# A change to a kernel

A Trainium2 kernel in Tile for eight cores. Each change is traced through the code before it is run; then its result is given, and at the end why.

## The inputs

From the reference program:

~~~python
kernel_name = 'mk_adaln_d1_jaxref_r4_70e246'
_drawn_inputs = setup_float32
def setup_float32(seed: int=0):
    np.random.seed(seed)
    _w = jnp.asarray
    def _L0_attn_setup():
        import jax, jax.numpy as jnp
        import numpy as np
        N_HEADS = 16
        D_MODEL = 256
        SEQ_LEN = 512
        BATCH = 4
        key = jax.random.key(0)
        k1, k2, k3 = jax.random.split(key, 3)
        std = 1.0 / np.sqrt(D_MODEL)
        x = jax.random.normal(k1, (BATCH, SEQ_LEN, D_MODEL), dtype=jnp.float32)
        w_qkv = std * jax.random.normal(k2, (D_MODEL, 3 * D_MODEL), dtype=jnp.float32)
        w_o = std * jax.random.normal(k3, (D_MODEL, D_MODEL), dtype=jnp.float32)
        return {'x': x, 'w_qkv': w_qkv, 'w_o': w_o}
    _L0_attn_in = _L0_attn_setup()
    def _L0_ffn_setup():
        import jax, jax.numpy as jnp
        import numpy as np
        N_EXPERTS = 8
        TOP_K = 2
        D_MODEL = 256
        HIDDEN = 1024
        ROUTED_H = 256
        BATCH, SEQ = (2, 1024)
        key = jax.random.key(0)
        ks = jax.random.split(key, 8)
        std = 0.02
        return {'x': jax.random.normal(ks[0], (BATCH, SEQ, D_MODEL), dtype=jnp.float32), 'w12': std * jax.random.normal(ks[1], (N_EXPERTS, 2 * ROUTED_H, D_MODEL), dtype=jnp.float32), 'w3': std * jax.random.normal(ks[2], (N_EXPERTS, D_MODEL, ROUTED_H), dtype=jnp.float32), 'shared_w1': std * jax.random.normal(ks[3], (HIDDEN, D_MODEL), dtype=jnp.float32), 'shared_w2': std * jax.random.normal(ks[4], (HIDDEN, D_MODEL), dtype=jnp.float32), 'shared_w3': std * jax.random.normal(ks[5], (D_MODEL, HIDDEN), dtype=jnp.float32), 'router_w': std * jax.random.normal(ks[6], (N_EXPERTS, D_MODEL), dtype=jnp.float32), 'expert_bias': jnp.zeros((N_EXPERTS,), dtype=jnp.float32)}
    _L0_ffn_in = _L0_ffn_setup()
    _L0_c = _w((lambda *s: np.random.randn(*s).astype(np.float32) * 0.05)(8, 256))
    _L0_wmod = _w((lambda *s: np.random.randn(*s).astype(np.float32) * 0.05)(256, 6 * 256) * 256 ** (-0.5))
    _d = {'L0_attn_x': _L0_attn_in['x'], 'L0_attn_w_qkv': _L0_attn_in['w_qkv'], 'L0_attn_w_o': _L0_attn_in['w_o'], 'L0_ffn_w12': _L0_ffn_in['w12'], 'L0_ffn_w3': _L0_ffn_in['w3'], 'L0_ffn_shared_w1': _L0_ffn_in['shared_w1'], 'L0_ffn_shared_w2': _L0_ffn_in['shared_w2'], 'L0_ffn_shared_w3': _L0_ffn_in['shared_w3'], 'L0_ffn_router_w': _L0_ffn_in['router_w'], 'L0_ffn_expert_bias': _L0_ffn_in['expert_bias'], 'L0_c': _L0_c, 'L0_wmod': _L0_wmod}
    _x0 = _d['L0_attn_x']
    _d['L0_attn_x'] = jax.random.normal(jax.random.fold_in(jax.random.key(0), 1), (8, 1024, 256), dtype=_x0.dtype)
    del _x0
    return _d
def setup_float32(seed=0):
    import zlib
    import numpy as np
    out = dict(_drawn_inputs(seed))
    spreads = {'L0_ffn_expert_bias': (0.0, 0.8)}
    factors = {'L0_ffn_w12': 8.0,
     'L0_ffn_w3': 8.0,
     'L0_ffn_shared_w1': 6.794,
     'L0_ffn_shared_w2': 6.728,
     'L0_ffn_shared_w3': 6.709,
     'L0_ffn_router_w': 8.0}
    for name, (base, spread) in spreads.items():
        noise = np.random.default_rng([zlib.crc32(name.encode()), seed]).standard_normal(out[name].shape)
        drawn = base * np.exp(spread * noise) if base else spread * noise
        out[name] = jnp.asarray(drawn.astype(out[name].dtype))
    for name, factor in factors.items():
        out[name] = (out[name] * factor).astype(out[name].dtype)
    return out
def setup_inputs():
    return {k: jnp.asarray(v).astype(jnp.bfloat16) for k, v in setup_float32(0).items()}
~~~

## The kernel

This version passes the check below. Lines that stand in the diff are not repeated here, as marked.

~~~python
from concourse import mybir
import concourse.bass as bass
BF = mybir.dt.bfloat16
F32 = mybir.dt.float32
U32 = mybir.dt.uint32
ALU = mybir.AluOpType
AF = mybir.ActivationFunctionType
AX = mybir.AxisListType
CORES = ("core_a", "core_b", "hbm")
W = 2304
def input_shard_spec():
    return {
        "L0_attn_x": (CORES, None, None),
        "L0_c": (CORES, None),
        "L0_ffn_w12": (CORES, None, None),
        "L0_ffn_w3": (CORES, None, None),
        "L0_ffn_shared_w1": (CORES, None),
        "L0_ffn_shared_w2": (CORES, None),
        "L0_ffn_shared_w3": (None, CORES),
    }
def kernel(tc, ins, outs):
    nc = tc.nc
    out = outs[0]
    x_d = ins["L0_attn_x"]
    c_d = ins["L0_c"]
    wqkv_d, wo_d = ins["L0_attn_w_qkv"], ins["L0_attn_w_o"]
    w12_d, w3_d = ins["L0_ffn_w12"], ins["L0_ffn_w3"]
    s1_d, s2_d, s3_d = ins["L0_ffn_shared_w1"], ins["L0_ffn_shared_w2"], ins["L0_ffn_shared_w3"]
    rw_d, eb_d, wmod_d = ins["L0_ffn_router_w"], ins["L0_ffn_expert_bias"], ins["L0_wmod"]
    V, S, G, T = nc.vector, nc.scalar, nc.gpsimd, nc.tensor
    ALLC = [list(range(8))]
# ... lines 32 to 88 stand in the diff
        x1 = cp.tile([128, 8, 256], F32, name="x1")
        h2T = cp.tile([128, 2, 1024], BF, name="h2T")
        modc = cp.tile([128, 8], F32, name="modc")
        gabs = cp.tile([128, 512], F32, name="gabs")
# ... lines 93 to 304 stand in the diff
                    src = h2T[:, q % 2, 256 * b + 128 * u:256 * b + 128 * u + 128] if q < 2 else h2l[:, q % 2, 128 * u:128 * u + 128]
                    T.matmul(pl[:, u, :], src, rwT[:, q % 2, :], start=(q == 0), stop=(q == 3))
            sc8 = wp.tile([128, 2, 8], F32, name="sc8")
            S.activation(sc8[:], pl[:], AF.Tanh, scale=0.5)
            V.tensor_scalar(out=sc8[:], in0=sc8[:], scalar1=0.5, scalar2=0.5, op0=ALU.mult, op1=ALU.add)
            bi = wp.tile([128, 2, 8], F32, name="bi")
            V.tensor_tensor(out=bi[:], in0=sc8[:], in1=eb[:, None, :].to_broadcast([128, 2, 8]), op=ALU.add)
            mx = wp.tile([128, 2, 8], F32, name="mx")
            ix = wp.tile([128, 2, 8], U32, name="ix")
            for u in range(2):
                V.max_with_indices(out_max=mx[:, u, :], out_indices=ix[:, u, :], in_=bi[:, u, :])
            ixf = wp.tile([128, 2, 2], F32, name="ixf")
            V.tensor_copy(ixf[:], ix[:, :, 0:2])
            m0 = wp.tile([128, 2, 8], F32, name="m0")
            m1 = wp.tile([128, 2, 8], F32, name="m1")
            V.tensor_tensor(out=m0[:], in0=iota8[:], in1=ixf[:, :, 0:1].to_broadcast([128, 2, 8]), op=ALU.is_equal)
            V.tensor_tensor(out=m1[:], in0=iota8[:], in1=ixf[:, :, 1:2].to_broadcast([128, 2, 8]), op=ALU.is_equal)
# ... lines 322 to 412 stand in the diff
~~~

## The check

Each version is built for the chip and then run in the instruction-level simulator with its race detector on. The run must end, and the outputs must be finite and agree with the reference within bounds. A version can fail by a data race, a semaphore race, a deadlock, NaN or inf, wrong values, a read of memory that it has not written, or a refusal by the build. The simulator fills memory that was never written with NaN and refuses most reads of bytes that still belong to an earlier tile. Tile gives a tile its slot at its first write; tiles of one tag take their slots in the order in which the code first writes them, while other ready work may be reordered; a deadlock over slots is found when the kernel is built.

## Change 1, to the kernel above

~~~diff
--- before.py
+++ after.py
@@ -32,57 +32,51 @@
     with tc.sbuf_pool(name="const", bufs=1) as cp, tc.sbuf_pool(name="work", bufs=3) as wp, \
             tc.sbuf_pool(name="pt", bufs=6) as ptp, tc.sbuf_pool(name="hb", bufs=3) as hbp, \
             tc.tile_pool(name="dram", bufs=1, space=bass.MemoryType.DRAM) as dp, \
-            tc.psum_pool(name="ps_sc", bufs=2) as ps_sc, tc.psum_pool(name="ps_o", bufs=1) as ps_o, \
-            tc.psum_pool(name="ps_m", bufs=2) as ps_m, tc.psum_pool(name="ps_y", bufs=1) as ps_y:
+            tc.psum_pool(name="ps_sc", bufs=2) as ps_sc, tc.psum_pool(name="ps_o", bufs=2) as ps_o, \
+            tc.psum_pool(name="ps_m", bufs=2) as ps_m, \
+            tc.manual_schedule(engines={mybir.EngineType.PE, mybir.EngineType.Activation}):
         x_sb = cp.tile([128, 8, 256], BF, name="x_sb")
         xv = x_d[0, :, :].rearrange("(t p) d -> p t d", p=128)
-        nc.sync.dma_start(out=x_sb[:, 0:4, :], in_=xv[:, 0:4, :])
         cT = cp.tile([128, 2], BF, name="cT")
+        wmod = cp.tile([128, 2, 1536], BF, name="wmod")
+        wmv = wmod_d[:, :].rearrange("(k p) n -> p k n", p=128)
+        wqkv = cp.tile([128, 2, 16, 48], BF, name="wqkv")
+        wn = cp.tile([128, 4, 256], BF, name="wn")
+        wn3 = cp.tile([128, 2, 256], BF, name="wn3")
+        ws1 = cp.tile([128, 256], BF, name="ws1")
+        ws2 = cp.tile([128, 256], BF, name="ws2")
+        ws3 = cp.tile([128, 2, 128], BF, name="ws3")
+        rw = cp.tile([8, 256], BF, name="rw")
+        eb = cp.tile([128, 8], BF, name="eb")
+        wo = cp.tile([128, 2, 256], BF, name="wo")
+        nc.sync.dma_start(out=x_sb[:, 0:2, :], in_=xv[:, 0:2, :])
         nc.scalar.dma_start(out=cT[:], in_=c_d[0, :].rearrange("(k p) -> p k", p=128))
-        nc.sync.dma_start(out=x_sb[:, 4:8, :], in_=xv[:, 4:8, :])
-        wmod = cp.tile([128, 2, 1536], BF, name="wmod")
-        nc.scalar.dma_start(out=wmod[:], in_=wmod_d[:, :].rearrange("(k p) n -> p k n", p=128))
-        wqkv = cp.tile([128, 2, 16, 48], BF, name="wqkv")
+        nc.sync.dma_start(out=x_sb[:, 2:8, :], in_=xv[:, 2:8, :])
+        nc.scalar.dma_start(out=wmod[:, :, 0:512], in_=wmv[:, :, 0:512])
         nc.sync.dma_start(out=wqkv[:], in_=wqkv_d[:, :].rearrange("(k p) (h c) -> p k h c", p=128, h=16))
-        wn = cp.tile([128, 4, 256], BF, name="wn")
-        nc.scalar.dma_start(out=wn[:], in_=w12_d[0, :, :].rearrange("(a p) d -> p a d", p=128))
-        wn3 = cp.tile([128, 2, 256], BF, name="wn3")
-        nc.scalar.dma_start(out=wn3[:], in_=w3_d[0, :, :].rearrange("(a p) d -> p a d", p=128))
-        ws1 = cp.tile([128, 256], BF, name="ws1")
+        nc.sync.dma_start(out=wn[:], in_=w12_d[0, :, :].rearrange("(a p) d -> p a d", p=128))
+        nc.sync.dma_start(out=wn3[:], in_=w3_d[0, :, :].rearrange("(a p) d -> p a d", p=128))
         nc.sync.dma_start(out=ws1[:], in_=s1_d[:, :])
-        ws2 = cp.tile([128, 256], BF, name="ws2")
         nc.sync.dma_start(out=ws2[:], in_=s2_d[:, :])
-        ws3 = cp.tile([128, 2, 128], BF, name="ws3")
         nc.sync.dma_start(out=ws3[:], in_=s3_d[:, :].rearrange("(a p) h -> p a h", p=128))
-        rw = cp.tile([8, 256], BF, name="rw")
+        nc.sync.dma_start(out=wmod[:, :, 512:1536], in_=wmv[:, :, 512:1536])
+        nc.sync.dma_start(out=wo[:], in_=wo_d[:, :].rearrange("(k p) n -> p k n", p=128))
         nc.sync.dma_start(out=rw[:], in_=rw_d[:, :])
-        eb = cp.tile([128, 8], BF, name="eb")
         nc.sync.dma_start(out=eb[:], in_=eb_d[:].partition_broadcast(128))
-        wo = cp.tile([128, 2, 256], BF, name="wo")
-        nc.sync.dma_start(out=wo[:], in_=wo_d[:, :].rearrange("(k p) n -> p k n", p=128))
-        zero = cp.tile([128, 128], BF, name="zero")
-        G.memset(zero[:], 0.0)
-        ident = cp.tile([128, 128], BF, name="ident")
-        G.affine_select(out=ident[:], in_=zero[:], pattern=[[-1, 128]], base=0, channel_multiplier=1,
-                        compare_op=ALU.not_equal, fill=1.0)
-        identf = cp.tile([128, 128], F32, name="identf")
-        G.tensor_copy(identf[:], ident[:])
+        warm = cp.tile([128, 512], BF, name="warm")
+        V.memset(warm[:], 0.0)
         neghalf = cp.tile([128, 2], F32, name="neghalf")
         G.memset(neghalf[:], -0.5)
-        iota8 = cp.tile([128, 2, 8], F32, name="iota8")
-        for e in range(8):
-            G.memset(iota8[:, :, e:e + 1], float(e))
-        VO = cp.tile([128, 8, 16, 17], BF, name="VO")
-        G.memset(VO[:, :, :, 16:17], 1.0)
+        ident = cp.tile([128, 128], BF, name="ident")
+        G.affine_select(out=ident[:], in_=warm[:, 0:128], pattern=[[-1, 128]], base=0, channel_multiplier=1,
+                        compare_op=ALU.not_equal, fill=1.0)
+        tload = cp.tile([128, 1], F32, name="tload")
+        S.activation(tload[:], warm[:, 0:1], AF.Exp)
+        z = cp.tile([128, 8, 256], BF, name="z")
+        hT = cp.tile([128, 2, 1024], BF, name="hT")
         wqp = cp.tile([128, 2, 16, 32], BF, name="wqp")
         wkp = cp.tile([128, 2, 16, 32], BF, name="wkp")
-        for k in range(2):
-            S.copy(wqp[:, k, :, 0:16], wqkv[:, k, :, 0:16])
-            S.mul(wqp[:, k, :, 16:32], wqkv[:, k, :, 0:16], -1.0)
-            S.copy(wkp[:, k, :, 0:16], wqkv[:, k, :, 16:32])
-            S.mul(wkp[:, k, :, 16:32], wqkv[:, k, :, 16:32], -1.0)
-        z = cp.tile([128, 8, 256], BF, name="z")
-        hT = cp.tile([128, 2, 1024], BF, name="hT")
+        VO = cp.tile([128, 8, 16, 17], BF, name="VO")
         QT = cp.tile([128, 4, 1024], BF, name="QT")
         KT = cp.tile([128, 4, 1024], BF, name="KT")
         AT = cp.tile([128, 2, 1024], BF, name="AT")
@@ -93,212 +87,238 @@
         gbc = cp.tile([128, 512], BF, name="gbc")
         wsh = cp.tile([128, W], BF, name="wsh")
         wall = cp.tile([128, 8, W], BF, name="wall")
-        mine = cp.tile([128, 8, 256], BF, name="mine")
-        every = cp.tile([128, 4, 8, 512], BF, name="every")
         gB = cp.tile([128, 8, 1024], BF, name="gB")
         g_d = dp.tile([4, 8, 256], BF, name="g_d")
+        identf = cp.tile([128, 128], F32, name="identf")
+        iota8 = cp.tile([128, 2, 8], F32, name="iota8")
+        pwm = ps_m.tile([128, 512], F32, name="pwm", tag="m")
+        for _ in range(18):
+            T.matmul(pwm[:], warm[:, 0:128], warm[:], start=True, stop=True)
         sF = cp.tile([128, 2], F32, name="sF")
         S.activation(sF[:], cT[:], AF.Exp, scale=-1.0)
+        for k in range(2):
+            S.copy(wqp[:, k, :, 0:16], wqkv[:, k, :, 0:16])
+            S.mul(wqp[:, k, :, 16:32], wqkv[:, k, :, 0:16], -1.0)
+            S.copy(wkp[:, k, :, 0:16], wqkv[:, k, :, 16:32])
+            S.mul(wkp[:, k, :, 16:32], wqkv[:, k, :, 16:32], -1.0)
         V.tensor_scalar_add(sF[:], sF[:], 1.0)
         V.reciprocal(sF[:], sF[:])
         V.tensor_tensor(out=sF[:], in0=sF[:], in1=cT[:], op=ALU.mult)
         sT = cp.tile([128, 2, 2], BF, name="sT")
         V.tensor_copy(sT[:, 0, :], sF[:])
         V.tensor_tensor(out=sT[:, 1, :], in0=sF[:], in1=sT[:, 0, :], op=ALU.subtract)
-        sB = cp.tile([128, 2, 2, 128], BF, name="sB")
-        V.tensor_copy(sB[:].rearrange("p a k n -> p (a k) n"),
-                      sT[:].rearrange("p a (k o) -> p (a k) o", o=1).to_broadcast([128, 4, 128]))
-        pm = ps_m.tile([128, 512], F32, name="pm", tag="m")
-        for i, col in enumerate([0, 128, 256, 384, 768, 896, 1024, 1152]):
-            for q in range(4):
-                T.matmul(pm[:, i:i + 1], wmod[:, q % 2, col:col + 128], sT[:, q // 2, q % 2:q % 2 + 1],
-                         start=(q == 0), stop=(q == 3))
-        V.tensor_copy(modc[:], pm[:, 0:8])
-        for i in (2, 6):
-            V.tensor_scalar_add(modc[:, i:i + 2], modc[:, i:i + 2], 1.0)
-        for tp in range(4):
+        def mod_cols(cols, base):
+            pm = ps_m.tile([128, 512], F32, name="pm", tag="m")
+            for i, col in enumerate(cols):
+                for k in range(2):
+                    T.matmul(pm[:, i:i + 1], wmod[:, k, col:col + 128], sT[:, 0, k:k + 1], start=(k == 0), stop=(k == 1))
+            V.tensor_copy(modc[:, base:base + 2], pm[:, 0:2])
+            V.tensor_scalar_add(modc[:, base + 2:base + 4], pm[:, 2:4], 1.0)
+        mod_cols([0, 128, 256, 384], 0)
+        def ln_stats(src, tp):
             mv = wp.tile([128, 2, 2], F32, name="mv")
             for u in range(2):
                 st = wp.tile([128, 6], F32, name="st")
-                V.bn_stats(out=st[:], in_=x_sb[:, 2 * tp + u, :])
+                V.bn_stats(out=st[:], in_=src[:, 2 * tp + u, :])
                 V.bn_aggr(out=mv[:, u, :], in_=st[:])
             rs = wp.tile([128, 2], F32, name="rs")
             G.tensor_scalar(out=rs[:], in0=mv[:, :, 1], scalar1=1e-5, scalar2=None, op0=ALU.add)
             G.tensor_tensor(out=rs[:], in0=rs[:], in1=neghalf[:], op=ALU.pow)
-            pt = ps_m.tile([128, 2, 256], BF, name="pt", tag="m")
+            return mv, rs
+        def ln1(tp):
+            mv, rs = ln_stats(x_sb, tp)
             for u in range(2):
                 t = 2 * tp + u
                 V.tensor_scalar(out=z[:, t, :], in0=x_sb[:, t, :], scalar1=mv[:, u, 0:1], scalar2=rs[:, u:u + 1],
                                 op0=ALU.subtract, op1=ALU.mult)
-                for k in range(2):
-                    T.transpose(pt[:, k, 128 * u:128 * u + 128], z[:, t, 128 * k:128 * k + 128], ident[:])
-            for k in range(2):
-                V.tensor_scalar(out=hT[:, k, 256 * tp:256 * tp + 256], in0=pt[:, k, :], scalar1=modc[:, 2 + k:3 + k],
+        def proj(b, first):
+            ts = slice(256 * b, 256 * b + 256)
+            pt = ps_m.tile([128, 2, 256], BF, name="pt", tag="m")
+            for u in range(2):
+                for k in range(2):
+                    T.transpose(pt[:, k, 128 * u:128 * u + 128], z[:, 2 * b + u, 128 * k:128 * k + 128], ident[:])
+            for k in range(2):
+                V.tensor_scalar(out=hT[:, k, ts], in0=pt[:, k, :], scalar1=modc[:, 2 + k:3 + k],
                                 scalar2=modc[:, k:k + 1], op0=ALU.mult, op1=ALU.add)
-        def qk_proj(g, hf, on_act):
-            for i, (wsrc, dst) in enumerate(((wqp, QT), (wkp, KT))):
-                pq = ps_m.tile([128, 512], F32, name="pq", tag="m")
-                for k in range(2):
-                    T.matmul(pq[:], wsrc[:, k, 4 * g:4 * g + 4, :].rearrange("p h c -> p (h c)"),
-                             hT[:, k, 512 * hf:512 * hf + 512], start=(k == 0), stop=(k == 1))
-                if on_act and i == 1:
-                    S.copy(dst[:, g, 512 * hf:512 * hf + 512], pq[:])
+            yield 300
+            for g in range(4):
+                pq = ps_m.tile([128, 2, 256], F32, name="pq", tag="m")
+                for i, wsrc in enumerate((wqp, wkp)):
+                    for k in range(2):
+                        T.matmul(pq[:, i, :], wsrc[:, k, 4 * g:4 * g + 4, :].rearrange("p h c -> p (h c)"),
+                                 hT[:, k, ts], start=(k == 0), stop=(k == 1))
+                V.tensor_copy(QT[:, g, ts], pq[:, 0, :])
+                if first:
+                    S.copy(KT[:, g, ts], pq[:, 1, :])
                 else:
-                    V.tensor_copy(dst[:, g, 512 * hf:512 * hf + 512], pq[:])
-        def v_proj(t, on_act):
-            pv = ps_m.tile([128, 16, 16], F32, name="pv", tag="m")
-            for k in range(2):
-                T.matmul(pv[:], hT[:, k, 128 * t:128 * t + 128], wqkv[:, k, :, 32:48], start=(k == 0), stop=(k == 1))
-            if on_act:
-                S.copy(VO[:, t, :, 0:16], pv[:])
-            else:
-                V.tensor_copy(VO[:, t, :, 0:16], pv[:])
-        for g in range(4):
-            qk_proj(g, 0, True)
-        for t in range(4):
-            v_proj(t, True)
-        blocks = []
-        for k in range(2):
-            for a in range(4):
-                blocks.append((wn[:, a, 128 * k:128 * k + 128], 512 * k + 128 * a))
-        for hc in range(2):
+                    V.tensor_copy(KT[:, g, ts], pq[:, 1, :])
+                yield 530
+                if g == 0:
+                    pv = ps_m.tile([128, 2, 16, 16], F32, name="pv", tag="m")
+                    for u in range(2):
+                        t = 2 * b + u
+                        for k in range(2):
+                            T.matmul(pv[:, u], hT[:, k, 128 * t:128 * t + 128], wqkv[:, k, :, 32:48],
+                                     start=(k == 0), stop=(k == 1))
+                    V.tensor_copy(VO[:, 2 * b:2 * b + 2, :, 0:16].rearrange("p t h c -> p (t h) c"),
+                                  pv[:].rearrange("p t h c -> p (t h) c"))
+                    yield 530
+        ln1(0)
+        G.memset(VO[:, :, :, 16:17], 1.0)
+        pj = proj(0, True)
+        for _ in range(3):
+            next(pj)
+        for b in range(1, 4):
+            ln1(b)
+        G.tensor_copy(identf[:], ident[:])
+        for e in range(8):
+            G.memset(iota8[:, :, e:e + 1], float(e))
+        def weights():
+            blocks = []
+            for k in range(2):
+                for a in range(4):
+                    blocks.append((wn[:, a, 128 * k:128 * k + 128], 512 * k + 128 * a))
+            for hc in range(2):
+                for a in range(2):
+                    blocks.append((wn3[:, a, 128 * hc:128 * hc + 128], 1024 + 256 * hc + 128 * a))
+            for k in range(2):
+                blocks.append((ws1[:, 128 * k:128 * k + 128], 1536 + 128 * k))
+            for k in range(2):
+                blocks.append((ws2[:, 128 * k:128 * k + 128], 1792 + 128 * k))
             for a in range(2):
-                blocks.append((wn3[:, a, 128 * hc:128 * hc + 128], 1024 + 256 * hc + 128 * a))
-        for k in range(2):
-            blocks.append((ws1[:, 128 * k:128 * k + 128], 1536 + 128 * k))
-        for k in range(2):
-            blocks.append((ws2[:, 128 * k:128 * k + 128], 1792 + 128 * k))
-        for a in range(2):
-            blocks.append((ws3[:, a, :], 2048 + 128 * a))
-        for q in range(0, 18, 4):
-            nb = min(4, 18 - q)
-            pw = ps_m.tile([128, 512], BF, name="pwt", tag="m")
-            for i in range(nb):
-                T.transpose(pw[:, 128 * i:128 * i + 128], blocks[q + i][0], ident[:])
-            c0 = blocks[q][1]
-            S.copy(wsh[:, c0:c0 + 128 * nb], pw[:, 0:128 * nb])
-        with tc.collective(replica_groups=ALLC, shared_outs=[wall[:]], sems=1) as cc:
-            inc = cc.remote_dma_broadcast_einops(wall[:], wsh[:], remote_sem=cc.sems[0], repeat="R p f -> S p R f")
-            cc.wait_inc(cc.sems[0], 16, acquire=[wall[:]])
-        pg = ps_m.tile([128, 512], F32, name="pg", tag="m")
-        for i, col in enumerate([512, 1280]):
-            for q in range(4):
-                T.matmul(pg[:, 256 * i:256 * i + 256], sB[:, q // 2, q % 2, :], wmod[:, q % 2, col:col + 256],
-                         start=(q == 0), stop=(q == 3))
-        sg = cp.tile([128, 512], F32, name="sg")
-        V.tensor_scalar(out=sg[:], in0=pg[:], scalar1=0.0, scalar2=2.0, op0=ALU.is_ge, op1=ALU.mult)
-        S.activation(gabs[:], pg[:], AF.Abs)
-        V.tensor_scalar_max(gabs[:], gabs[:], 0.25)
-        V.scalar_tensor_tensor(out=gbc[:], in0=sg[:], scalar=-1.0, in1=gabs[:], op0=ALU.add, op1=ALU.mult)
-        V.tensor_tensor(out=wo[:], in0=wo[:], in1=gbc[:, None, 0:256].to_broadcast([128, 2, 256]), op=ALU.mult)
+                blocks.append((ws3[:, a, :], 2048 + 128 * a))
+            for q in range(0, 18, 4):
+                nb = min(4, 18 - q)
+                pw = ps_m.tile([128, 512], BF, name="pwt", tag="m")
+                for i in range(nb):
+                    T.transpose(pw[:, 128 * i:128 * i + 128], blocks[q + i][0], ident[:])
+                c0 = blocks[q][1]
+                V.tensor_copy(wsh[:, c0:c0 + 128 * nb], pw[:, 0:128 * nb])
+                yield 280
+            with tc.collective(replica_groups=ALLC, shared_outs=[wall[:]], sems=1) as cc:
+                cc.remote_dma_broadcast_einops(wall[:], wsh[:], remote_sem=cc.sems[0], repeat="R p f -> S p R f")
+                cc.wait_inc(cc.sems[0], 16, acquire=[wall[:]])
         gb2 = cp.tile([128, 256], BF, name="gb2")
-        V.tensor_scalar_mul(gb2[:], gbc[:, 256:512], 0.5)
         rwT = cp.tile([128, 2, 8], BF, name="rwT")
-        pr = ps_m.tile([128, 2, 8], BF, name="pr", tag="m")
-        for k in range(2):
-            T.transpose(pr[:, k, :], rw[:, 128 * k:128 * k + 128], ident[0:8, 0:8])
-        V.tensor_copy(rwT[:], pr[:])
-        for r in range(8):
-            G.tensor_tensor(out=wall[:, r, 2048:2304], in0=wall[:, r, 2048:2304], in1=gb2[:], op=ALU.mult)
-        for r in range(8):
-            for i in range(2):
-                c0 = 1024 + 256 * i
-                G.tensor_tensor(out=wall[:, r, c0:c0 + 256], in0=wall[:, r, c0:c0 + 256], in1=gb2[:], op=ALU.mult)
-        def attention(b):
-            steps = [(g, ktp, jp) for g in range(4) for ktp in range(b + 1) for jp in range(2)]
-            tiles = {}
-            def qk(s):
-                g, ktp, jp = s
-                diag = ktp == b
-                sc = ps_sc.tile([128, 2, 512], F32, name="sc", tag="sc")
-                for kk in range(2):
-                    kt = 2 * ktp + kk
-                    q0 = 256 * b + (128 if diag and kk else 0)
-                    n = 256 * b + 256 - q0
-                    for jj in range(2):
-                        j = 2 * jp + jj
-                        T.matmul(sc[:, jj, 256 * kk:256 * kk + n], KT[32 * j:32 * j + 32, g, 128 * kt:128 * kt + 128],
-                                 QT[32 * j:32 * j + 32, g, q0:q0 + n], start=True, stop=True)
-                ncol = 384 if diag else 512
-                p = ptp.tile([128, 2, 512], BF, name="ptile", tag="pt")
-                S.activation(p[:, :, 0:ncol], sc[:, :, 0:ncol], AF.Exp, scale=1.0 / 32.0)
-                if diag:
-                    pd = p[:].rearrange("p j (a c) -> p j a c", c=256)[:, :, :, 0:128]
-                    G.affine_select(out=pd, in_=pd, pattern=[[0, 2], [0, 2], [1, 128]],
-                                    base=0, channel_multiplier=-1, compare_op=ALU.is_ge, fill=0.0)
-                tiles[s] = p
-            po = {}
-            def pv(s):
-                g, ktp, jp = s
-                diag = ktp == b
-                if ktp == 0 and jp == 0:
-                    po[g] = ps_o.tile([128, 2, 4, 17], F32, name="po", tag="o")
-                o, p = po[g], tiles.pop(s)
-                first = ktp == 0 and jp == 0
-                for kk in range(2):
-                    kt = 2 * ktp + kk
-                    for jj in range(2):
-                        j = 2 * jp + jj
-                        for u in range(2):
-                            if diag and kk and u == 0:
-                                continue
-                            c0 = 256 * kk + (128 * u if not (diag and kk) else 0)
-                            T.matmul(o[:, u, j, :], p[:, jj, c0:c0 + 128], VO[:, kt, 4 * g + j, :],
-                                     start=first, stop=(kt == 2 * b + u), skip_group_check=True)
-                            first = False
-            at = wp.tile([128, 2, 256], BF, name="at")
-            for i, s in enumerate(steps):
-                if i == 0:
-                    qk(steps[0])
-                    if len(steps) > 1:
-                        qk(steps[1])
-                if i + 2 < len(steps):
-                    qk(steps[i + 2])
-                pv(s)
-                g = s[0]
-                if s[1] == b and s[2] == 1:
-                    rc = wp.tile([128, 2, 4], F32, name="rc")
-                    V.reciprocal(rc[:], po[g][:, :, :, 16])
-                    V.tensor_tensor(out=at[:, :, 64 * g:64 * g + 64].rearrange("p u (j d) -> p u j d", j=4),
-                                    in0=po[g][:, :, :, 0:16],
-                                    in1=rc[:].rearrange("p u (j o) -> p u j o", o=1).to_broadcast([128, 2, 4, 16]),
-                                    op=ALU.mult)
-                yield
+        def gating():
+            mod_cols([768, 896, 1024, 1152], 4)
+            sB = cp.tile([128, 2, 2, 128], BF, name="sB")
+            V.tensor_copy(sB[:].rearrange("p a k n -> p (a k) n"),
+                          sT[:].rearrange("p a (k o) -> p (a k) o", o=1).to_broadcast([128, 4, 128]))
+            yield 250
+            pg = ps_m.tile([128, 512], F32, name="pg", tag="m")
+            for i, col in enumerate([512, 1280]):
+                for q in range(4):
+                    T.matmul(pg[:, 256 * i:256 * i + 256], sB[:, q // 2, q % 2, :], wmod[:, q % 2, col:col + 256],
+                             start=(q == 0), stop=(q == 3))
+            sg = cp.tile([128, 512], F32, name="sg")
+            V.tensor_scalar(out=sg[:], in0=pg[:], scalar1=0.0, scalar2=2.0, op0=ALU.is_ge, op1=ALU.mult)
+            S.activation(gabs[:], pg[:], AF.Abs)
+            V.tensor_scalar_max(gabs[:], gabs[:], 0.25)
+            V.scalar_tensor_tensor(out=gbc[:], in0=sg[:], scalar=-1.0, in1=gabs[:], op0=ALU.add, op1=ALU.mult)
+            V.tensor_tensor(out=wo[:], in0=wo[:], in1=gbc[:, None, 0:256].to_broadcast([128, 2, 256]), op=ALU.mult)
+            V.tensor_scalar_mul(gb2[:], gbc[:, 256:512], 0.5)
+            yield 1050
+            pr = ps_m.tile([128, 2, 8], BF, name="pr", tag="m")
+            for k in range(2):
+                T.transpose(pr[:, k, :], rw[:, 128 * k:128 * k + 128], ident[0:8, 0:8])
+            V.tensor_copy(rwT[:], pr[:])
+            yield 100
+        def fold():
+            for r in range(8):
+                G.tensor_tensor(out=wall[:, r, 2048:2304], in0=wall[:, r, 2048:2304], in1=gb2[:], op=ALU.mult)
+        def fold3():
+            for r in range(8):
+                for i in range(2):
+                    c0 = 1024 + 256 * i
+                    G.tensor_tensor(out=wall[:, r, c0:c0 + 256], in0=wall[:, r, c0:c0 + 256], in1=gbc[:, 256:512], op=ALU.mult)
+        steps = [(b, g, ktp, jp) for b in range(4) for g in range(4) for ktp in range(b + 1) for jp in range(2)]
+        tiles, po, ats = {}, {}, {}
+        def qk(s):
+            b, g, ktp, jp = s
+            diag = ktp == b
+            sc = ps_sc.tile([128, 2, 512], F32, name="sc", tag="sc")
+            for kk in range(2):
+                kt = 2 * ktp + kk
+                q0 = 256 * b + (128 if diag and kk else 0)
+                n = 256 * b + 256 - q0
+                for jj in range(2):
+                    j = 2 * jp + jj
+                    T.matmul(sc[:, jj, 256 * kk:256 * kk + n], KT[32 * j:32 * j + 32, g, 128 * kt:128 * kt + 128],
+                             QT[32 * j:32 * j + 32, g, q0:q0 + n], start=True, stop=True)
+            ncol = 384 if diag else 512
+            p = ptp.tile([128, 2, 512], BF, name="ptile", tag="pt")
+            S.activation(p[:, :, 0:ncol], sc[:, :, 0:ncol], AF.Exp, scale=1.0 / 32.0)
+            if diag:
+                pd = p[:].rearrange("p j (a c) -> p j a c", c=256)[:, :, :, 0:128]
+                G.affine_select(out=pd, in_=pd, pattern=[[0, 2], [0, 2], [1, 128]],
+                                base=0, channel_multiplier=-1, compare_op=ALU.is_ge, fill=0.0)
+            tiles[s] = p
+        def pv(s):
+            b, g, ktp, jp = s
+            diag = ktp == b
+            first = ktp == 0 and jp == 0
+            if first:
+                po[b, g] = ps_o.tile([128, 2, 4, 17], F32, name="po", tag="o")
+                if g == 0:
+                    ats[b] = wp.tile([128, 2, 256], BF, name="at")
+            o, p = po[b, g], tiles.pop(s)
+            for kk in range(2):
+                kt = 2 * ktp + kk
+                for jj in range(2):
+                    j = 2 * jp + jj
+                    for u in range(2):
+                        if diag and kk and u == 0:
+                            continue
+                        c0 = 256 * kk + (128 * u if not (diag and kk) else 0)
+                        T.matmul(o[:, u, j, :], p[:, jj, c0:c0 + 128], VO[:, kt, 4 * g + j, :],
+                                 start=first, stop=(kt == 2 * b + u), skip_group_check=True)
+                        first = False
+            if ktp == b and jp == 1:
+                at = ats[b]
+                rc = wp.tile([128, 2, 4], F32, name="rc")
+                V.reciprocal(rc[:], o[:, :, :, 16])
+                V.tensor_tensor(out=at[:, :, 64 * g:64 * g + 64].rearrange("p u (j d) -> p u j d", j=4),
+                                in0=o[:, :, :, 0:16],
+                                in1=rc[:].rearrange("p u (j o) -> p u j o", o=1).to_broadcast([128, 2, 4, 16]),
+                                op=ALU.mult)
+        def post(b):
+            at = ats[b]
+            cs = slice(256 * b, 256 * b + 256)
+            yield 0
             pa = ps_m.tile([128, 2, 256], BF, name="pa", tag="m")
             for u in range(2):
                 for k in range(2):
                     T.transpose(pa[:, k, 128 * u:128 * u + 128], at[:, u, 128 * k:128 * k + 128], ident[:])
-            V.tensor_copy(AT[:, :, 256 * b:256 * b + 256], pa[:])
-        def post(b):
+            V.tensor_copy(AT[:, :, cs], pa[:])
+            yield 300
             pw = ps_m.tile([128, 2, 256], F32, name="pw", tag="m")
             for u in range(2):
                 t = 2 * b + u
                 for k in range(2):
                     T.matmul(pw[:, u, :], AT[:, k, 128 * t:128 * t + 128], wo[:, k, :], start=(k == 0), stop=(k == 1))
             V.tensor_tensor(out=x1[:, 2 * b:2 * b + 2, :], in0=pw[:], in1=x_sb[:, 2 * b:2 * b + 2, :], op=ALU.add)
-            mv = wp.tile([128, 2, 2], F32, name="mv")
-            for u in range(2):
-                st = wp.tile([128, 6], F32, name="st")
-                V.bn_stats(out=st[:], in_=x1[:, 2 * b + u, :])
-                V.bn_aggr(out=mv[:, u, :], in_=st[:])
-            rs = wp.tile([128, 2], F32, name="rs")
-            G.tensor_scalar(out=rs[:], in0=mv[:, :, 1], scalar1=1e-5, scalar2=None, op0=ALU.add)
-            G.tensor_tensor(out=rs[:], in0=rs[:], in1=neghalf[:], op=ALU.pow)
+            mv, rs = ln_stats(x1, b)
+            zf = wp.tile([128, 2, 256], F32, name="zf")
+            for u in range(2):
+                V.tensor_scalar(out=zf[:, u, :], in0=x1[:, 2 * b + u, :], scalar1=mv[:, u, 0:1], scalar2=rs[:, u:u + 1],
+                                op0=ALU.subtract, op1=ALU.mult)
+            yield 530
+            yield 530
+            yield 530
             pt = ps_m.tile([128, 2, 256], F32, name="ptf", tag="m")
             for u in range(2):
-                zf = wp.tile([128, 256], F32, name="zf")
-                V.tensor_scalar(out=zf[:], in0=x1[:, 2 * b + u, :], scalar1=mv[:, u, 0:1], scalar2=rs[:, u:u + 1],
-                                op0=ALU.subtract, op1=ALU.mult)
-                for k in range(2):
-                    T.transpose(pt[:, k, 128 * u:128 * u + 128], zf[:, 128 * k:128 * k + 128], identf[:])
+                for k in range(2):
+                    T.transpose(pt[:, k, 128 * u:128 * u + 128], zf[:, u, 128 * k:128 * k + 128], identf[:])
             h2f = wp.tile([128, 2, 256], F32, name="h2f", bufs=2)
             h2l = wp.tile([128, 2, 256], BF, name="h2l", bufs=2)
-            cs = slice(256 * b, 256 * b + 256)
             for k in range(2):
                 V.tensor_scalar(out=h2f[:, k, :], in0=pt[:, k, :], scalar1=modc[:, 6 + k:7 + k],
                                 scalar2=modc[:, 4 + k:5 + k], op0=ALU.mult, op1=ALU.add)
             V.tensor_copy(h2T[:, :, cs], h2f[:])
             G.tensor_tensor(out=h2l[:], in0=h2f[:], in1=h2T[:, :, cs], op=ALU.subtract)
+            yield 530
+            yield 530
             pl = ps_m.tile([128, 2, 8], F32, name="pl", tag="m")
             for u in range(2):
                 for q in range(4):
@@ -322,91 +342,137 @@
             V.tensor_tensor(out=m0[:], in0=m0[:], in1=m1[:], op=ALU.add)
             ga = wp.tile([128, 2, 8], BF, name="ga")
             V.tensor_tensor(out=ga[:], in0=m0[:], in1=sc8[:], op=ALU.mult)
+            yield 200
+            routed_prep[b] = ga
+        routed_prep = {}
+        def gate_bcast(b):
+            ga = routed_prep[b]
             pgt = ps_m.tile([8, 256], BF, name="pgt", tag="m")
             for u in range(2):
                 T.transpose(pgt[:, 128 * u:128 * u + 128], ga[:, u, :], ident[:])
             gT = wp.tile([8, 256], BF, name="gT")
             V.tensor_copy(gT[:], pgt[:])
             nc.sync.dma_start(out=g_d[b, :, :], in_=gT[:])
-            nc.sync.dma_start(out=gB[:, :, cs], in_=g_d[b, :, :].partition_broadcast(128))
-        def ffn(b, last):
+            nc.sync.dma_start(out=gB[:, :, 256 * b:256 * b + 256], in_=g_d[b, :, :].partition_broadcast(128))
+            yield 100
+        def shared(b):
             cs = slice(256 * b, 256 * b + 256)
-            py = ps_y.tile([128, 2, 256], F32, name="py", tag="y")
-            units = [(r, -1) for r in range(8)] + [(r, i) for r in range(8) for i in range(2)]
-            prev = None
-            xg = None
-            def emit_out(p):
-                hh, w, n = p
-                for u in range(2):
-                    T.matmul(py[:, u, :], hh[:, 128 * u:128 * u + 128], w, start=(n == 0 and u == 0), stop=(n == 23),
-                             skip_group_check=True)
-            for n, (r, i) in enumerate(units):
-                if i < 0:
-                    l1 = lambda k: wall[:, r, 1536 + 128 * k:1664 + 128 * k]
-                    l2 = lambda k: wall[:, r, 1792 + 128 * k:1920 + 128 * k]
-                    w = wall[:, r, 2048:2304]
-                    r2 = lambda k: h2T[:, k, cs]
-                else:
-                    if i == 0:
-                        xg = hbp.tile([128, 2, 256], BF, name="xg")
-                        G.tensor_tensor(out=xg[:], in0=h2T[:, :, cs], in1=gB[:, None, r, cs].to_broadcast([128, 2, 256]),
-                                        op=ALU.mult)
-                    l1 = lambda k: wall[:, r, 512 * k + 128 * i:512 * k + 128 * i + 128]
-                    l2 = lambda k: wall[:, r, 512 * k + 256 + 128 * i:512 * k + 128 * i + 384]
-                    w = wall[:, r, 1024 + 256 * i:1280 + 256 * i]
-                    xgc = xg
-                    r2 = lambda k: xgc[:, k, :]
+            hh = hbp.tile([128, 8, 256], BF, name="hhs", bufs=2)
+            for r in range(8):
                 ph = ps_m.tile([128, 2, 256], F32, name="ph", tag="m")
-                for k in range(2):
-                    T.matmul(ph[:, 0, :], l1(k), h2T[:, k, cs], start=(k == 0), stop=(k == 1))
-                for k in range(2):
-                    T.matmul(ph[:, 1, :], l2(k), r2(k), start=(k == 0), stop=(k == 1))
+                for h in range(2):
+                    for k in range(2):
+                        c0 = 1536 + 256 * h + 128 * k
+                        T.matmul(ph[:, h, :], wall[:, r, c0:c0 + 128], h2T[:, k, cs], start=(k == 0), stop=(k == 1))
                 th = hbp.tile([128, 256], BF, name="th")
                 S.activation(th[:], ph[:, 0, :], AF.Tanh, scale=0.5)
                 uu = hbp.tile([128, 256], BF, name="uu")
                 V.scalar_tensor_tensor(out=uu[:], in0=th[:], scalar=1.0, in1=ph[:, 0, :], op0=ALU.add, op1=ALU.mult)
-                hh = hbp.tile([128, 256], BF, name="hh")
-                V.tensor_tensor(out=hh[:], in0=uu[:], in1=ph[:, 1, :], op=ALU.mult)
+                V.tensor_tensor(out=hh[:, r, :], in0=uu[:], in1=ph[:, 1, :], op=ALU.mult)
+                yield 530
+            yield 530
+            py = ps_m.tile([128, 2, 256], F32, name="py", tag="m")
+            for u in range(2):
+                for r in range(8):
+                    T.matmul(py[:, u, :], hh[:, r, 128 * u:128 * u + 128], wall[:, r, 2048:2304], start=(r == 0), stop=(r == 7))
+                yield 1050
+            V.tensor_tensor(out=x1[:, 2 * b:2 * b + 2, :], in0=py[:], in1=x1[:, 2 * b:2 * b + 2, :], op=ALU.add)
+        from collections import deque
+        pend = deque()
+        state = dict(acc=0.0)
+        def fill(budget):
+            state["acc"] += budget
+            while pend and state["acc"] > 0:
+                try:
+                    state["acc"] -= next(pend[0])
+                except StopIteration:
+                    pend.popleft()
+            if not pend:
+                state["acc"] = 0.0
+        def run_until(gen):
+            while gen in pend:
+                try:
+                    next(pend[0])
+                except StopIteration:
+                    pend.popleft()
+        gens = {}
+        gens["w"] = weights()
+        for b in range(1, 4):
+            gens["p", b] = proj(b, False)
+        for _ in pj:
+            pass
+        pend.append(gens["w"])
+        pend.append(gens["p", 1])
+        pend.append(gating())
+        pend.append(gens["p", 2])
+        pend.append(gens["p", 3])
+        n = len(steps)
+        qk(steps[0])
+        qk(steps[1])
+        for i in range(n):
+            b = steps[i][0]
+            if i + 2 < n:
+                b2 = steps[i + 2][0]
+                if b2 != steps[i + 1][0]:
+                    run_until(gens["p", b2])
+                qk(steps[i + 2])
+            if i >= 1:
+                pv(steps[i - 1])
+                if steps[i][0] != steps[i - 1][0]:
+                    pb = steps[i - 1][0]
+                    if pb == 0:
+                        run_until(gens["p", 3])
+                        fold()
+                    pend.append(post(pb))
+                    pend.append(shared(pb))
+                    pend.append(gate_bcast(pb))
+            fill(700 if b == 0 else 420)
+        pv(steps[n - 1])
+        pend.append(post(3))
+        pend.append(gate_bcast(3))
+        pend.append(shared(3))
+        while pend:
+            fill(1e6)
+        fold3()
+        mine = cp.tile([128, 8, 256], BF, name="mine")
+        every = cp.tile([128, 4, 8, 512], BF, name="every")
+        for hf in range(2):
+            cs = slice(512 * hf, 512 * hf + 512)
+            pys = [ps_o.tile([128, 2, 256], F32, name="pyr", tag="o") for _ in range(2)]
+            prev = None
+            def emit_out(p):
+                hh, w, nn = p
+                for u in range(4):
+                    T.matmul(pys[u // 2][:, u % 2, :], hh[:, 128 * u:128 * u + 128], w, start=(nn == 0 and u % 2 == 0),
+                             stop=(nn == 15), skip_group_check=True)
+            for nn in range(16):
+                r, i = nn // 2, nn % 2
+                if i == 0:
+                    xg = hbp.tile([128, 2, 512], BF, name="xg")
+                    G.tensor_tensor(out=xg[:], in0=h2T[:, :, cs], in1=gB[:, None, r, cs].to_broadcast([128, 2, 512]),
+                                    op=ALU.mult)
+                ph = ps_sc.tile([128, 2, 512], F32, name="phr", tag="sc")
+                for k in range(2):
+                    c0 = 512 * k + 128 * i
+                    T.matmul(ph[:, 0, :], wall[:, r, c0:c0 + 128], h2T[:, k, cs], start=(k == 0), stop=(k == 1))
+                for k in range(2):
+                    c0 = 512 * k + 256 + 128 * i
+                    T.matmul(ph[:, 1, :], wall[:, r, c0:c0 + 128], xg[:, k, :], start=(k == 0), stop=(k == 1))
+                sl = hbp.tile([128, 512], BF, name="sl")
+                S.activation(sl[:], ph[:, 0, :], AF.Silu)
+                hh = hbp.tile([128, 512], BF, name="hhr")
+                V.tensor_tensor(out=hh[:], in0=sl[:], in1=ph[:, 1, :], op=ALU.mult)
                 if prev is not None:
                     emit_out(prev)
-                prev = (hh, w, n)
-                yield
+                prev = (hh, wall[:, r, 1024 + 256 * i:1280 + 256 * i], nn)
             emit_out(prev)
-            V.tensor_tensor(out=mine[:, 2 * b:2 * b + 2, :], in0=py[:], in1=x1[:, 2 * b:2 * b + 2, :], op=ALU.add)
-            with tc.collective(replica_groups=ALLC, shared_outs=[every[:, b]], sems=1) as cc:
-                cc.remote_dma_broadcast_einops(every[:, b], mine[:, 2 * b:2 * b + 2, :].rearrange("p t d -> p (t d)"),
-                                               remote_sem=cc.sems[0], repeat="R p f -> S p R f")
-                cc.wait_inc(cc.sems[0], 16, acquire=[every[:, b]])
-            for r in range(8):
-                eng = nc.sync
-                eng.dma_start(out=out[r, 256 * b:256 * b + 256, :].rearrange("(t p) d -> p t d", p=128),
-                              in_=every[:, b, r, :].rearrange("p (t d) -> p t d", t=2))
-        def drain(gen):
-            for _ in gen:
-                pass
-        drain(attention(0))
-        post(0)
-        for g in range(4):
-            qk_proj(g, 1, False)
-        for t in range(4, 8):
-            v_proj(t, False)
-        from collections import deque
-        pend = deque()
-        pend.append(ffn(0, False))
-        def fill(n):
-            while n > 0 and pend:
-                try:
-                    next(pend[0])
-                    n -= 1
-                except StopIteration:
-                    pend.popleft()
-        for b in range(1, 4):
-            acc = 0.0
-            for _ in attention(b):
-                acc += 0.8
-                if acc >= 1:
-                    fill(1)
-                    acc -= 1
-            post(b)
-            pend.append(ffn(b, b == 3))
-        fill(1000)
+            for u in range(2):
+                b = 2 * hf + u
+                V.tensor_tensor(out=mine[:, 2 * b:2 * b + 2, :], in0=pys[u][:], in1=x1[:, 2 * b:2 * b + 2, :], op=ALU.add)
+                with tc.collective(replica_groups=ALLC, shared_outs=[every[:, b]], sems=1) as cc:
+                    cc.remote_dma_broadcast_einops(every[:, b], mine[:, 2 * b:2 * b + 2, :].rearrange("p t d -> p (t d)"),
+                                                   remote_sem=cc.sems[0], repeat="R p f -> S p R f")
+                    cc.wait_inc(cc.sems[0], 16, acquire=[every[:, b]])
+                for r in range(8):
+                    nc.sync.dma_start(out=out[r, 256 * b:256 * b + 256, :].rearrange("(t p) d -> p t d", p=128),
+                                      in_=every[:, b, r, :].rearrange("p (t d) -> p t d", t=2))
~~~

### Trace

1. Hunks in order.
   - Pools: `ps_o` goes to `bufs=2`, `ps_y` goes away, and `manual_schedule` fixes PE and Activation to code order.
   - Loads: `x_sb` is split 0:2 and 2:8, and `wmod` 0:512 and 512:1536. `warm`, `tload` and 18 warm-up matmuls into `pwm` are new.
   - Modulation: `mod_cols` uses only `sT[:, 0]`.
   - Projection: `proj(b)` puts Q and K of 256 columns in one `pq`, and V of two token tiles in one `pv`.
   - Attention: one flat `steps` list, with `qk` two ahead and `pv` one behind.
   - FFN: split into `shared(b)` with `hhs`, `py` in tag "m", and a routed tail with `phr` in tag "sc" and `pyr` in tag "o". `fold3` scales by `gbc`, and Silu is used there.
   - `mine` and `every` are declared later; `zf` and `xg` double.

2. PSUM. `sc` and `phr` are `[128, 2, 512]` F32, 4096 bytes, two banks, so two buffers take 4. Tag "o" holds `po` (544 bytes) and `pyr` (2048), so 2 banks. Tag "m" has at most 2048 bytes, 2 banks. The sum is 8 of 8.

3. SBUF grows, so it is added up per tag, slots times tile.
   - Const: x_sb 4096, wmod 6144, wqkv 3072, wn 2048, wn3 1024, ws1/ws2/ws3 1536, rw 512, wo 1024, warm 1024, ident 256 make 20736. z and hT 8192, wqp and wkp 4096, VO 4352, QT and KT 16384, AT 4096 make 57856. x1 8192, h2T 4096, gabs 2048, gbc 1024, wsh 4608, wall 36864, gB 16384 make 131072. identf, gb2, sB, sg 4096, mine 4096, every 32768 make 172032, plus about 320 small.
   - Work: zf 6144, h2f 4096, h2l 2048, at 3072, gT 1536 and small ones, about 18624. `pt`: 12288. `hb`: hhs 8192, th and uu 3072, xg 6144, sl and hhr 6144, 23552.
   - Total 226816 bytes. That is under 224 KiB (229376) by 2560, but over the roughly 208 KiB (212992) that the Trainium skill's SBUF page gives after descriptor scratch. If every const tile keeps its own bytes to the end, the build has no space.

4. Do all those bytes live together? The first write of `mine` is the tail's `V.tensor_tensor(out=mine[...])`, and `every` is first written by the collective after it. By then the last reads of z, hT, wqp, wkp, VO, QT, KT and AT, 37152 bytes, are past: `while pend: fill(1e6)` has issued everything. A slot is taken at first write and each tile has a release after its accessors, so the peak by lifetime is near 190 KB. Whether the const pool reuses a released tile's bytes for another tag is not printed; this stays open as the main risk.

5. Slot deadlock with PE and Activation in code order? `sc`: `qk(steps[i+2])` needs the slot of step i, released by the Exp of step i, earlier in Activation order. `ptile`: outstanding steps i-1 to i+2 are four of six. `po`: pairs (b, g) are consecutive, and V frees each before the next but one. "m": only `next(pend[0])` runs, so generators do not interleave; `py` stays open over `yield 1050`, but `qk` and `pv` take no "m" slot. Every dependency points backward in code.

6. Does `at` with three buffers stall at b=3? `ats[3]` needs `at` of b=0 read. `post(0)` heads `pend` after `run_until(gens["p", 3])` has emptied the earlier entries; its transposes follow `yield 0` directly. They are issued in block 1, long before block 3.

7. First trips of projection. `pj` gets three `next` calls: 300 after `hT`, 530 after g=0, 530 after V. The rest runs in `for _ in pj`. `qk(steps[0])` then has QT and KT columns 0:256. At the change to block 1, 2 or 3, `run_until(gens["p", b2])` precedes `qk`, so KT, QT and VO rows through 2b+1 exist. The ones column is set by `G.memset(VO[:, :, :, 16:17], 1.0)`. No unwritten read appears.

8. Accumulation bits. `pq` halves are sequential groups in one bank; the second `start` clears bits, not data, and the first half is finished, as the PSUM page allows. `po` starts only on the first matmul of ktp=0, jp=0; the first matmul on each of the other column groups finds clear bits and overwrites. Tail: `start=(nn == 0 and u % 2 == 0)` starts once in each of two `pyr` banks, and u=1, u=3 overwrite on clear bits. `py` runs u=0 to completion before u=1 starts.

9. Bank sharing of V and S. `pq` is read by V for Q and S for K in the first block, one bank. Both go through tracked tiles; Tile serialises two engines in one bank. In the tail, Silu reads bank 0 of `phr` and V bank 1.

10. Weights and folds. `weights()` fills `wsh` in chunks of 512, the last 256, ending at 2304, then broadcasts. `fold` multiplies columns 2048:2304 by `gb2`, whose writer is in `gating()`, drained by `run_until(gens["p", 3])` before `fold()`. `fold3` runs before the tail matmuls and multiplies 1024:1536 by `gbc[:, 256:512]` without 0.5; Silu already carries the half that `(tanh+1)*x` lacks, while `shared` keeps tanh with the halved `gb2`. Scaling agrees.

11. Values. The low part of `sT` is dropped from the shift and scale columns. Their sums are of order 1e-3, so the loss is near 1e-6. The 0.25 gate still uses both parts in `pg`. `mod_cols` writes shifts at base and scales plus 1 at base+2, matching reads `modc[2+k]` and `modc[6+k]`.

12. Routed tail reads. `gB` of b=3 comes from `gate_bcast(3)` before the tail; `h2T` from `post(3)`. `x1` gets the shared sum in `shared(b)` before `mine` reads it. hf=0 gives b=0,1 and hf=1 gives b=2,3; `cs` matches.

13. Operand rules. No GpSimd instruction touches PSUM: `fold`, `fold3`, `xg`, `h2l`, `rs` use SBUF. V instructions have at most one PSUM tensor input. `identf` and `iota8` are written before `post(0)`. `pwm` and `tload` are written and never read, harmless.

14. Weighing. Ordering, banks, slots, bits and scale all close. The one unresolved point is SBUF: the plain sum passes 208 KiB but not 224 KiB, and the late first writes of `mine` and `every` leave room by lifetime. The riskiest access is the in-place `fold` of `wall`, closed by `run_until(gens["p", 3])`. The forecast is a pass, with a no-space refusal as the alternative.

Verdict before the run: it passes the check (chance of passing: 63 in 100).

### Result

The version was refused by the build.

~~~text
ValueError: Not enough space for pool "hb" with 23 kb per partition, max_allocated=0 in MemoryType.SB. There was 9.34375 kb per partition left
Pool allocated at kernel.py:40
~~~

## Trying a fix

Steps 3 and 4 found this fault: the counted `hb` total of 23552 bytes is the message's 23 kb, while 9.34375 kb, 9568 bytes, was left. So late first writes shrink no pool, and 13984 bytes must go. Dead ring `pt` can hold `xg`, `sl` and `hhr`; dead `z` can hold `mine`.

~~~diff
--- before.py
+++ after.py
@@ -73,5 +73,5 @@
         tload = cp.tile([128, 1], F32, name="tload")
         S.activation(tload[:], warm[:, 0:1], AF.Exp)
-        z = cp.tile([128, 8, 256], BF, name="z")
+        z = cp.tile([128, 8, 256], BF, name="z", tag="z")
         hT = cp.tile([128, 2, 1024], BF, name="hT")
         wqp = cp.tile([128, 2, 16, 32], BF, name="wqp")
@@ -435,5 +435,5 @@
             fill(1e6)
         fold3()
-        mine = cp.tile([128, 8, 256], BF, name="mine")
+        mine = cp.tile([128, 8, 256], BF, name="mine", tag="z")
         every = cp.tile([128, 4, 8, 512], BF, name="every")
         for hf in range(2):
@@ -449,5 +449,5 @@
                 r, i = nn // 2, nn % 2
                 if i == 0:
-                    xg = hbp.tile([128, 2, 512], BF, name="xg")
+                    xg = ptp.tile([128, 2, 512], BF, name="xg", tag="pt")
                     G.tensor_tensor(out=xg[:], in0=h2T[:, :, cs], in1=gB[:, None, r, cs].to_broadcast([128, 2, 512]),
                                     op=ALU.mult)
@@ -459,7 +459,7 @@
                     c0 = 512 * k + 256 + 128 * i
                     T.matmul(ph[:, 1, :], wall[:, r, c0:c0 + 128], xg[:, k, :], start=(k == 0), stop=(k == 1))
-                sl = hbp.tile([128, 512], BF, name="sl")
+                sl = ptp.tile([128, 512], BF, name="sl", tag="pt")
                 S.activation(sl[:], ph[:, 0, :], AF.Silu)
-                hh = hbp.tile([128, 512], BF, name="hhr")
+                hh = ptp.tile([128, 512], BF, name="hhr", tag="pt")
                 V.tensor_tensor(out=hh[:], in0=sl[:], in1=ph[:, 1, :], op=ALU.mult)
                 if prev is not None:
~~~

Pool `hb` falls by 12288 bytes to 11264, and `const` by 4096, leaving 13664 for it: 2400 bytes spare. The tail takes five `pt` tiles per two trips from six slots; each reused slot waits only for reads earlier in code, so no cycle arises. `z` is last read by the projections, long before `mine`. The remaining risk is a second fault in the large rewrite that the refusal hid. Chance of passing: 75 in 100.

The patched version passed the check.

The run confirms that the pools now fit; the patched version was not run on a chip. The try's "Steps 3 and 4 found this fault" is wrong for step 4, which only left reuse open and leaned the other way. The patch cures the fault: dead bytes are really shared. It gives up the separate buffers of `xg`, `sl` and `hhr`. The 2400 bytes to spare are fewer than the smallest move frees, 3072, so by the sum all four moves are needed; no smaller patch was run.

## Why change 1 failed

The build reserves each pool for every tag at once: slots times largest tile. A tile that is first written late still counts in full under a tag of its own; among the tiles of these pools, all open to the end and none placed by offset, a shared tag is what lets it take dead bytes. That is Tile's rule for tags, and the refusal bears it out. What protected these lines before the change was size: `mine` and `every` stood there under their own tags too, but "hb" needed only 7680 bytes (`xg` 3072; `th`, `uu` and `hh` 1536 each), and `zf` took 3072 rather than 6144.

On a chip. The build refuses this version, so no program exists and nothing reaches a chip.

The trace in hindsight. Step 4 went wrong. Step 3 had already reached 226816 bytes, about 14,000 over the roughly 208 KiB. Step 4 then asked whether "all those bytes live together", offered a peak "near 190 KB", and left the reuse across tags open; step 14 forecast a pass on it.

What was assumed unchecked is that a released `z` or `QT` would make room for `mine` or `every`. Both have names, hence default tags, of their own, and `cp` has `bufs=1`. First write fixes when a tile takes a slot of its tag; it does not merge tags. The patched version merges them by hand.

Step 4's 37152 should be 37120. Step 14 has the sum right, over 208 KiB and under 224 KiB; its false part is that the late first writes of `mine` and `every` "leave room by lifetime".

To carry over. When a change widens or adds tiles, sum the pools that are open together, as slots times largest tile per tag, against about 208 KiB, and count late tiles under their own tag in full, however dead the earlier ones are.
